# A change to a kernel

A Trainium2 kernel in raw Bass for eight cores. Each change is traced through the code before it is run; then its result is given, and at the end why.

## The inputs

From the reference program:

~~~python
kernel_name = 'mk_seq_preln_d1_jaxref_1024_6e90f3'
~~~

The reference program's inputs, by name, type and shape, before any split over the cores:

~~~text
L0_attn_x: float32 [8, 2048, 1024]
L0_attn_ln_gamma: float32 [1024]
L0_attn_ln_beta: float32 [1024]
L0_attn_light_qkv_w: float32 [1024, 1536]
L0_attn_light_out_w: float32 [512, 1024]
L0_attn_q_route_tok: float32 [1024]
L0_attn_kv_route_tok: float32 [1024]
L0_attn_heavy_gamma: float32 [1024]
L0_attn_heavy_q_w: float32 [1024, 512]
L0_attn_heavy_kv_w: float32 [8, 128, 1024]
L0_attn_heavy_null_kv: float32 [2, 8, 64]
L0_attn_heavy_out_w: float32 [512, 1024]
L0_attn_null_q_token: float32 [1024]
L0_ffn_Wg: float32 [8, 1024]
L0_ffn_W1: float32 [8, 2048, 1024]
L0_ffn_b1: float32 [8, 2048]
L0_ffn_A1: float32 [8, 16, 1024]
L0_ffn_B1: float32 [8, 2048, 16]
L0_ffn_W2: float32 [8, 1024, 2048]
L0_ffn_b2: float32 [8, 1024]
L0_ffn_A2: float32 [8, 16, 2048]
L0_ffn_B2: float32 [8, 1024, 16]
L0_ffn_W3: float32 [8, 2048, 1024]
L0_ffn_b3: float32 [8, 2048]
L0_ffn_A3: float32 [8, 16, 1024]
L0_ffn_B3: float32 [8, 2048, 16]
~~~

## The kernel

This version passes the check below. Parts that the changes do not touch are left out, as marked.

~~~python
import math
import numpy as np
import ml_dtypes
import concourse.bass as bass
import concourse.mybir as mybir
from concourse.bass_utils import run_bass_kernel_spmd
F32 = mybir.dt.float32
BF16 = mybir.dt.bfloat16
I32 = mybir.dt.int32
AF = mybir.ActivationFunctionType
ALU = mybir.AluOpType
AX = mybir.AxisListType
BF = ml_dtypes.bfloat16
# ... lines 14 to 19 stand in the diff
    pos = np.arange(2048, dtype=np.float64)[:, None] * invf[None]
    cs = np.concatenate([np.cos(pos), np.sin(pos)], axis=1).astype(np.float32)
    c["cs"] = np.ascontiguousarray(cs.reshape(16, 128, 64).transpose(1, 0, 2))
    i_idx = np.arange(128)[:, None]
    j_idx = np.arange(256)[None, :]
    ok = (j_idx - i_idx >= 0) & (j_idx - i_idx <= 128)
    m = [ok, ok & (j_idx >= 64), ok & (j_idx < 192)]
    m = [np.tile(np.where(v, 0.0, -1e30), (1, 2)) for v in m]
    c["maskb"] = np.ascontiguousarray(np.stack(m, 1).astype(BF))
    c["idbf"] = np.eye(128, dtype=BF)
    c["idf"] = np.eye(128, dtype=np.float32)
    c["ones_f"] = np.ones((128, 128), np.float32)
    c["im99"] = np.broadcast_to(np.arange(8, dtype=np.float32) - 99.0, (128, 8)).copy()
    c["tri"] = np.triu(np.ones((128, 128), np.float32), 1).astype(BF)
    c["ones_bb"] = np.ones((128, 128), BF)
    c["ebase"] = np.broadcast_to(np.arange(8, dtype=np.float32) * STR, (128, 8)).copy()
    c["epad"] = c["ebase"] + np.arange(128, dtype=np.float32)[:, None]
# ... lines 37 to 42 stand in the diff
    return c
def _host_layout(inputs):
    g = lambda k: np.ascontiguousarray(np.asarray(inputs[k], dtype=np.float32))
    L = {}
    x = np.asarray(inputs["L0_attn_x"], dtype=np.float32)
    L["_x"] = [np.ascontiguousarray(x[b]) for b in range(8)]
    L["wqkv"] = g("L0_attn_light_qkv_w")
    L["wlo"] = np.ascontiguousarray(
        g("L0_attn_light_out_w").reshape(2, 2, 2, 64, 1024).transpose(0, 2, 1, 3, 4)
        .reshape(512, 1024))
    L["whq"] = g("L0_attn_heavy_q_w")
    hkv = g("L0_attn_heavy_kv_w")
    L["wk_t"] = np.ascontiguousarray(hkv[:, 0:64, :].transpose(2, 0, 1).reshape(1024, 512))
    L["wv_t"] = np.ascontiguousarray(hkv[:, 64:128, :].transpose(2, 0, 1).reshape(1024, 512))
    L["whout"] = g("L0_attn_heavy_out_w")
    nkv = g("L0_attn_heavy_null_kv")
    nkb = np.zeros((128, 4, 8), np.float32)
    nvb = np.zeros((8, 512), np.float32)
    for h in range(8):
        nkb[64 * (h % 2):64 * (h % 2) + 64, h // 2, h] = nkv[0, h]
        nvb[h, 64 * h:64 * h + 64] = nkv[1, h]
    L["nkb"] = nkb
    L["nvb"] = nvb
    L["gb"] = np.ascontiguousarray(np.concatenate(
        [g("L0_attn_ln_gamma").reshape(8, 128).T, g("L0_attn_ln_beta").reshape(8, 128).T,
         g("L0_attn_heavy_gamma").reshape(8, 128).T], axis=1))
    L["nullq_row"] = np.ascontiguousarray(g("L0_attn_null_q_token").reshape(1, 1024))
    L["toks"] = np.ascontiguousarray(np.broadcast_to(
        np.concatenate([g("L0_attn_q_route_tok"), g("L0_attn_kv_route_tok")])[None],
        (128, 2048)))
    w1, w3, w2 = g("L0_ffn_W1"), g("L0_ffn_W3"), g("L0_ffn_W2")
    w13 = np.stack([w1, w3], 1).reshape(8, 2, 8, 2, 128, 8, 128)
    L["w13h"] = np.ascontiguousarray(w13.transpose(0, 2, 6, 3, 1, 5, 4)).reshape(8, 8, 128, 4096)
    L["w2h"] = np.ascontiguousarray(
        w2.transpose(0, 2, 1).reshape(8, 4, 4, 128, 1024).transpose(0, 1, 3, 2, 4))
    a13 = np.zeros((8, 128, 8, 64), np.float32)
    a13[..., 0:16] = g("L0_ffn_A1").transpose(0, 2, 1).reshape(8, 8, 128, 16).transpose(0, 2, 1, 3)
    a13[..., 32:48] = g("L0_ffn_A3").transpose(0, 2, 1).reshape(8, 8, 128, 16).transpose(0, 2, 1, 3)
    L["a13"] = a13
    L["b13"] = np.ascontiguousarray(np.stack(
        [g("L0_ffn_B1").transpose(0, 2, 1), g("L0_ffn_B3").transpose(0, 2, 1)], 1))
    L["a2h"] = np.ascontiguousarray(
        g("L0_ffn_A2").transpose(0, 2, 1).reshape(8, 16, 128, 16).transpose(0, 2, 1, 3))
    L["b2t"] = np.ascontiguousarray(g("L0_ffn_B2").transpose(0, 2, 1))
    bia = np.zeros((24, 2048), np.float32)
    bia[0:8] = g("L0_ffn_b1")
    bia[8:16] = g("L0_ffn_b3")
    bia[16:24, 0:1024] = g("L0_ffn_b2")
    L["bias"] = bia
    L["wgp"] = np.ascontiguousarray(g("L0_ffn_Wg").T.reshape(8, 128, 8).transpose(1, 0, 2))
    return L
class Prog:
    def __init__(self, nc):
        self.nc = nc
        self.q = {e: [] for e in ENGS}
        self.h = {e: nc.alloc_semaphore("e_" + e) for e in ENGS[:4]}
        self.n = dict.fromkeys(ENGS, 0)
        self.d = {}
    def do(self, eng, emit, *waits):
        self.n[eng] += 1
        self.q[eng].append((waits, emit, self.h[eng], 1))
        return (self.h[eng], self.n[eng])
    def dma(self, eng, name, emit, *waits):
        if name not in self.d:
            self.d[name] = [self.nc.alloc_semaphore("d_" + name), 0]
        d = self.d[name]
        d[1] += 16
        self.q[eng].append((waits, emit, d[0], 16))
        return (d[0], d[1])
    def part(self, eng, emit, *waits):
        self.q[eng].append((waits, emit, None, 0))
    def run(self, name, tails):
        with self.nc.Block(name) as blk:
            for e in ENGS:
                def body(E, ops=self.q[e], tail=tails[e]):
                    seen = {}
                    for waits, emit, h, k in ops:
                        for w in waits:
                            if w is not None and seen.get(id(w[0]), 0) < w[1]:
                                E.wait_ge(*w)
                                seen[id(w[0])] = w[1]
                        if h is None:
                            emit(E)
                        else:
                            emit(E).then_inc(h, k)
                    tail(E)
                getattr(blk, e)(body)
def build():
    nc = bass.Bass("TRN2", target_bir_lowering=False)
    dr = {}
    for nm, shp, dt in [
            ("x", (2048, 1024), F32),
            ("wqkv", (1024, 1536), F32), ("wlo", (512, 1024), F32),
            ("whq", (1024, 512), F32), ("wk_t", (1024, 512), F32),
            ("wv_t", (1024, 512), F32), ("whout", (512, 1024), F32),
            ("nkb", (128, 4, 8), F32), ("nvb", (8, 512), F32), ("gb", (128, 24), F32),
            ("nullq_row", (1, 1024), F32), ("toks", (128, 2048), F32),
            ("w13h", (8, 8, 128, 4096), F32), ("w2h", (8, 4, 128, 4, 1024), F32),
            ("a13", (8, 128, 8, 64), F32), ("b13", (8, 2, 16, 2048), F32),
            ("a2h", (8, 128, 16, 16), F32),
            ("b2t", (8, 16, 1024), F32), ("bias", (24, 2048), F32),
# ... lines 144 to 150 stand in the diff
            ("idf", (128, 128), F32), ("ones_f", (128, 128), F32)]:
        dr[nm] = nc.dram_tensor(nm, list(shp), dt, kind="ExternalInput").ap()
    out_d = nc.dram_tensor("out", [2176, 1024], F32, kind="ExternalOutput").ap()
    xg = nc.dram_tensor("xg", [8 * STR, 528], I32, kind="Internal").ap()
    bsp = nc.dram_tensor("bsp", [24, 3, 2048], BF16, kind="Internal").ap()
    xq = nc.dram_tensor("xq", [2048, RW], F32, kind="Internal").ap()
    xk = nc.dram_tensor("xk", [2048, RW], F32, kind="Internal").ap()
    hrow = nc.dram_tensor("hrow", [1025, 1024], F32, kind="Internal").ap()
    BASE = (nc.sbuf_base + 31) & ~31
    P = Prog(nc)
    def sat(name, shape, dt, a):
        n = 1
        for v in shape[1:]:
            n *= v
        assert a + n * (2 if dt == BF16 else 4) <= 212_800, name
        return nc.alloc_sbuf_tensor_at(name, list(shape), dt, offset=BASE + a)
    class Region:
        def __init__(self, a, end):
            self.a, self.end = a, end
        def __call__(self, name, shape, dt):
            t = sat(name, shape, dt, self.a)
            n = 1
            for v in shape[1:]:
                n *= v
            self.a += (n * (2 if dt == BF16 else 4) + 31) & ~31
            assert self.a <= self.end, (name, self.a, self.end)
            return t
    pall = nc.alloc_psum_tensor("pall", [128, 4096], F32)
    def bank(i, n=1):
        return pall[:, 512 * i:512 * (i + n)]
    lightT = sat("lightT", [128, 4, 2048], BF16, 0)
    rowsF = sat("rowsF", [128, 16, RW], F32, 16384)
    xT = sat("xT", [128, 8, STR], BF16, 65536)
    wqkv = sat("wqkv", [128, 8, 1536], BF16, 100352)
    lq = sat("lq", [128, 4, 2048], BF16, 124928)
    lk = sat("lk", [128, 4, STR], BF16, 141312)
    lv = sat("lv", [128, 17, 512], BF16, 158720)
    xr = [sat(f"xr{i}", [128, 1024], F32, a) for i, a in enumerate(
        [176128, 180224, 184320, 188416, 0, 4096, 8192, 12288])]
    junk_s = sat("junk_s", [128, 1024], F32, 192512)
    toks = sat("toks", [128, 2, 1024], F32, 196608)
    R = Region(204800, 212_800)
    idf = R("idf", [128, 128], F32)
    idbf = R("idbf", [128, 128], BF16)
    maskb = R("maskb", [128, 3, 512], BF16)
    gb = R("gb", [128, 24], F32)
    trib = R("trib", [128, 128], BF16)
    onb = R("onb", [128, 128], BF16)
    ones_f = R("ones_f", [128, 128], F32)
    tokf = R("tokf", [128, 2, 16], F32)
    nkb = R("nkb", [128, 4, 8], BF16)
    nvb = R("nvb", [8, 512], BF16)
    zlr = R("zlr", [1, 640], BF16)
    hidx = R("hidx", [128, 16], I32)
    Q = Region(186368, 188416)
    MV = sat("MV", [128, 16, 2], F32, 61696)
    Z = Region(61696 + 128, 65536)
    s_rc = Z("s_rc", [128, 2, 16], F32)
    bst = [Z(f"bst{i}", [128, 12], F32) for i in range(4)]
    nmean = [Z(f"nmean{i}", [128, 4], F32) for i in range(2)]
    v3 = [Z(f"v3{i}", [128, 3, 4], F32) for i in range(2)]
    l3 = [Z(f"l3{i}", [128, 3, 4], F32) for i in range(2)]
    r3 = [Z(f"r3{i}", [128, 3, 4], F32) for i in range(2)]
    nb2 = [Z(f"nb2{i}", [128, 4], F32) for i in range(2)]
    h1 = [Z(f"h1{i}", [128, 4], F32) for i in range(2)]
    h2 = [Z(f"h2{i}", [128, 4], F32) for i in range(2)]
    smx = Z("smx", [128, 2], F32)
    smT = Z("smT", [2, 4], F32)
    na = Z("na", [128, 2], F32)
    mk = Z("mk", [128, 2], F32)
    mc = Z("mc", [128, 2], F32)
    ngm = Z("ngm", [128, 2], F32)
    psm = Z("psm", [128, 2], F32)
    lnS = Z("lnS", [128, 2], F32)
    u_rc = Z("u_rc", [128, 2, 16], F32)
    e_rc = Z("e_rc", [128, 2, 16], F32)
    n_rc = Z("n_rc", [128, 2, 16], F32)
    zb = Z("zb", [128, 2, 16], F32)
    lb = Z("lb", [128, 2, 16], F32)
    eqb = Z("eqb", [128, 2, 16], BF16)
    lbb = Z("lbb", [128, 2, 16], BF16)
    selb = Z("selb", [128, 2, 16], BF16)
    sel = Z("sel", [128, 2, 16], F32)
    pw = Z("pw", [128, 2, 16], F32)
# ... lines 235 to 241 stand in the diff
    flag = Z("flag", [128, 1], I32)
    posi = Z("posi", [128, 2, 16], I32)
    xld = {}
    def xload(c, *waits):
        xld[c] = P.dma("sync", f"xr{c % 8}", lambda E: E.dma_start(
            xr[c % 8][:, :], dr["x"][128 * c:128 * c + 128, :]), *waits)
    for c in range(8):
        xload(c)
    cst = {}
    for t, nm in [(idbf, "idbf"), (gb, "gb"), (toks, "toks"), (idf, "idf")]:
        d = dr[nm]
        if nm == "toks":
            d = d.rearrange("p (r f) -> p r f", r=2)
        cst[nm] = P.dma("scalar", "c_" + nm, lambda E, t=t, d=d: E.dma_start(t[...], d))
    for t, nm in [(maskb, "maskb"), (trib, "tri"), (onb, "ones_bb"), (ones_f, "ones_f")]:
        cst[nm] = P.dma("scalar", "c_more", lambda E, t=t, nm=nm: E.dma_start(t[...], dr[nm]))
# ... lines 258 to 263 stand in the diff
    pz = P.do("gpsimd", lambda E: E.memset(xT[:, :, STR - 64:STR], 0.0))
    wl = {}
    for i, nm in enumerate("qkv"):
        wl[nm] = P.dma("gpsimd", "w" + nm, lambda E, i=i: E.dma_start(
            wqkv[:, :, 512 * i:512 * i + 512],
            dr["wqkv"][:, 512 * i:512 * i + 512].rearrange("(c p) f -> p c f", p=128)), xld[2])
    nl = P.dma("gpsimd", "nl", lambda E: E.dma_start(nkb[...], dr["nkb"]))
    nl = P.dma("gpsimd", "nl", lambda E: E.dma_start(nvb[...], dr["nvb"]))
    pzl = P.do("gpsimd", lambda E: E.memset(zlr[:, :], 0.0))
    pzr = P.do("gpsimd", lambda E: E.memset(rowsF[:, :, 576:RW], 0.0))
    kz = P.do("gpsimd", lambda E: E.memset(lk[:, :, 0:64], 0.0))
    kz = P.do("gpsimd", lambda E: E.memset(lk[:, :, STR - 64:STR], 0.0))
    V = lambda fn, *w: P.do("vector", fn, *w)
    A = lambda fn, *w: P.do("scalar", fn, *w)
    T = lambda fn, *w: P.do("tensor", fn, *w)
    G = lambda fn, *w: P.do("gpsimd", fn, *w)
    xn_t, sc_t, ev_t, st_t = {}, {}, {}, {}
    pTA = bank(0, 4).bitcast(BF16).rearrange("p (d t) -> p d t", d=8)
    EPS = 1e-5
    def moments(q):
        b = q % 2
        ag = None
        for c in range(4 * q, 4 * q + 4):
            for n in range(2):
                a = V(lambda E, c=c, n=n: E.bn_stats(
                    bst[c % 4][:, 6 * n:6 * n + 6], xr[c % 8][:, 512 * n:512 * n + 512]), xld[c],
                    ag if n == 0 else None)
            ag = V(lambda E, c=c: E.bn_aggr(MV[:, c, :], bst[c % 4][:, :]), a)
        mean, var = MV[:, 4 * q:4 * q + 4, 0], MV[:, 4 * q:4 * q + 4, 1]
        V(lambda E: E.tensor_scalar(v3[b][:, 0, :], var, EPS, None, ALU.add), ag,
          st_t.get(("h", q - 2)))
        V(lambda E: E.tensor_scalar(v3[b][:, 1, :], var, 1.0 + EPS, EPS * EPS, ALU.mult,
                                    ALU.add))
        a = V(lambda E: E.tensor_scalar(v3[b][:, 2, :], var, 1e-30, None, ALU.max))
        st_t["m", q] = V(lambda E: E.tensor_scalar(nmean[b][:, :], mean, -1.0, None, ALU.mult))
        a = A(lambda E: E.activation(l3[b][...], v3[b][...], AF.Ln), a)
        st_t["l", q] = A(lambda E: E.activation(r3[b][...], l3[b][...], AF.Exp, scale=-0.5), a)
    def roots(q):
        b = q % 2
        a = V(lambda E: E.tensor_tensor(l3[b][...], r3[b][...], r3[b][...], ALU.mult),
              st_t["l", q])
        a = V(lambda E: E.tensor_tensor(l3[b][...], l3[b][...], v3[b][...], ALU.mult), a)
        a = V(lambda E: E.tensor_scalar(l3[b][...], l3[b][...], -0.5, 1.5, ALU.mult, ALU.add), a)
        r = V(lambda E: E.tensor_tensor(r3[b][...], r3[b][...], l3[b][...], ALU.mult), a)
        st_t["r", q] = V(lambda E: E.tensor_tensor(nb2[b][:, :], nmean[b][:, :], r3[b][:, 1, :],
                                                   ALU.mult), r, st_t["m", q],
                         xn_t.get(4 * q - 5))
        a = V(lambda E: E.tensor_tensor(v3[b][...], v3[b][...], r3[b][...], ALU.mult), r)
        V(lambda E: E.tensor_tensor(h1[b][:, :], v3[b][:, 1, :], r3[b][:, 0, :], ALU.mult), a)
        a = V(lambda E: E.tensor_tensor(h2[b][:, :], v3[b][:, 0, :], r3[b][:, 2, :], ALU.mult), a)
        st_t["h", q] = V(lambda E: E.scalar_tensor_tensor(
            rowsF[:, 4 * q:4 * q + 4, 576], h2[b][:, :], 32e12, h1[b][:, :], ALU.min, ALU.mult),
            a, csl, pzr)
    def tile(c):
        q, i = divmod(c, 4)
        b = q % 2
        xn_t[c] = A(lambda E: E.activation(rowsF[:, c, 0:512].bitcast(BF16), xr[c % 8][:, :],
                                           AF.Identity, bias=nb2[b][:, i:i + 1],
                                           scale=r3[b][:, 1, i:i + 1]), st_t["r", q])
        for r in range(2):
            sc_t[c] = V(lambda E, r=r: E.scalar_tensor_tensor(
                junk_s[:, :], xr[c % 8][:, :], nmean[b][:, i:i + 1], toks[:, r, :], ALU.add,
                ALU.mult, accum_out=s_rc[:, r, c:c + 1]), cst["toks"], sc_t.get("last"),
                st_t["m", q])
            sc_t["last"] = sc_t[c]
        if c + 8 < 16:
            xload(c + 8, xn_t[c], sc_t[c])
        if i == 3:
            sc_t["q"] = V(lambda E: E.tensor_tensor(
                s_rc[:, :, 4 * q:4 * q + 4], s_rc[:, :, 4 * q:4 * q + 4],
                r3[b][:, 0, :].unsqueeze(1).to_broadcast([128, 2, 4]), ALU.mult), sc_t[c],
                st_t["r", q])
        def tr(E):
            for d in range(8):
                ins = E.transpose(pTA[:, d, 128 * i:128 * i + 128],
                                  rowsF[:, c, 64 * d:64 * d + 64].bitcast(BF16), idbf[:, :])
            return ins
        T(tr, xn_t[c], cst["idbf"], ev_t.get((q - 1, 7)))
    def evict(gq):
        tt = (P.h["tensor"], P.n["tensor"])
        for d in range(8):
            ev_t[gq, d] = A(lambda E, d=d: E.activation(
                xT[:, d, 64 + 512 * gq:64 + 512 * gq + 512], pTA[:, d, :], AF.Identity,
                bias=gb[:, 8 + d:9 + d], scale=gb[:, d:d + 1]), tt, cst["gb"])
# ... lines 348 to 362 left out
            dst, src, sc = lv[:, j, :], po, 1.0
            w.append(pz)
            w.append(ev_t[gq, 7])
        else:
            o = 0 if what == "q" else 512
            def f(E):
                for d in range(8):
                    ins = E.matmul(po, wqkv[:, d, o + 128 * j:o + 128 * j + 128],
                                   xT[:, d, 64 + 512 * gq:64 + 512 * gq + 512],
                                   start=(d == 0), stop=(d == 7))
                return ins
            if what == "q":
                dst, src, sc = lq[:, j, 512 * gq:512 * gq + 512], po, 0.125
            else:
                dst, src, sc = lk[:, j, 64 + 512 * gq:64 + 512 * gq + 512], po, 1.0
            w += [ev_t[gq, 7]]
        m = T(f, *w)
        if flip:
            rfree[b] = A(lambda E: E.activation(dst, src, AF.Copy, scale=sc), m)
        else:
            rfree[b] = V(lambda E: E.tensor_scalar(dst, src, sc, None, ALU.mult), m)
        (v_t if what == "v" else qk_t)[what, j, gq] = rfree[b]
        return rfree[b]
    RPS = bank(7)
    b7 = [None]
    def T7(fn, *w):
        return T(fn, b7[0], *w)
    def R7(eng, fn, *w):
        b7[0] = P.do(eng, fn, *w)
        return b7[0]
    steps = []
    def bc2(t):
        return t.unsqueeze(2).to_broadcast([128, 2, 16])
    logk = math.log(1152.0)
    rt = {}
    def r_max():
        a = V(lambda E: E.tensor_reduce(smx[:, :], s_rc[...], axis=AX.X, op=ALU.max), sc_t["q"])
        a = T7(lambda E: E.transpose(RPS[0:2, 0:128], smx[:, :], idf[:, :]), a, cst["idf"])
        a = R7("vector", lambda E: E.tensor_reduce(smT[:, 2:3], RPS[0:2, 0:128], axis=AX.X,
                                                   op=ALU.max), a)
        a = V(lambda E: E.tensor_scalar(smT[:, 0:2], idf[0:2, 0:2], smT[:, 2:3], None,
                                        ALU.mult), a)
        a = T7(lambda E: E.matmul(RPS[:, 128:130], ones_f[0:2, :], smT[:, 0:2],
                                  start=True, stop=True), a, more)
        a = R7("vector", lambda E: E.tensor_copy(smx[:, :], RPS[:, 128:130]), a)
        rt["na"] = V(lambda E: E.memset(na[:, :], -4.0 * (logk - math.log(2048.0))), a)
    def r_a(cur):
        inv = 1.0 / cur
        a = V(lambda E: E.tensor_tensor(mc[:, :], smx[:, :], na[:, :], ALU.min), rt["na"])
        b = V(lambda E: E.tensor_tensor(u_rc[...], s_rc[...], bc2(na[:, :]), ALU.min))
        a = V(lambda E: E.tensor_scalar(ngm[:, :], mc[:, :], -inv, None, ALU.mult), a)
        k = V(lambda E: E.tensor_scalar(mk[:, :], mc[:, :], -cur * logk, None, ALU.add), a)
        for r in range(2):
            e = A(lambda E, r=r: E.activation(e_rc[:, r, :], u_rc[:, r, :], AF.Exp,
                                              bias=ngm[:, r:r + 1], scale=inv,
                                              accum_out=psm[:, r:r + 1]), k)
        rt["e"] = e
    def r_b(cur):
        a = T7(lambda E: E.matmul(RPS[:, 256:258], ones_f[:, :], psm[:, :], start=True,
                                  stop=True), rt["e"])
        a = R7("scalar", lambda E: E.activation(lnS[:, :], RPS[:, 256:258], AF.Ln), a)
        rt["na"] = V(lambda E: E.scalar_tensor_tensor(na[:, :], lnS[:, :], cur, mk[:, :],
                                                      ALU.mult, ALU.add), a)
    cur = 4.0
    steps += [r_max]
    for it in range(19):
        cur = max(cur * 0.7, 0.03)
        steps += [lambda c=cur: r_a(c), lambda c=cur: r_b(c)]
    def count(src, tok):
        a = V(lambda E: E.tensor_reduce(okf[:, :], src, axis=AX.X, op=ALU.add), tok)
        a = T7(lambda E: E.matmul(RPS[:, 264:266], ones_f[:, :], okf[:, :], start=True,
                                  stop=True), a)
        return R7("vector", lambda E: E.tensor_copy(cnts[:, :], RPS[:, 264:266]), a)
    def r_key():
        a = V(lambda E: E.tensor_tensor(n_rc[...], bc2(na[:, :]), s_rc[...], ALU.subtract),
              rt["na"])
        a = V(lambda E: E.tensor_scalar(n_rc[...], n_rc[...], 0.0, None, ALU.max), a)
        a = V(lambda E: E.tensor_scalar(zb[...], n_rc[...], 0.0, None, ALU.is_equal), a)
        rt["c"] = count(zb[...], a)
    def r_thr():
# ... lines 443 to 450 stand in the diff
                n = [0]
                def op(ins):
# ... lines 453 to 476 stand in the diff
        T(bisect_t, fl)
        tf = bc2(thr[:, :].bitcast(F32))
        b = V(lambda E: E.tensor_tensor(lb[...], n_rc[...], tf, ALU.is_lt), a)
        rt["eq"] = V(lambda E: E.tensor_tensor(eqb[...], n_rc[...], tf, ALU.is_equal), a)
        rt["c"] = count(lb[...], b)
    def prefix(dst, src, tok):
        def f(E):
            E.matmul(dst[:, :, :], trib[:, :], src[...], start=True, stop=False,
                     skip_group_check=True)
            for c in range(15):
                ins = E.matmul(dst[:, :, c + 1:16], onb[:, :],
                               src[:, :, c].unsqueeze(2).to_broadcast([128, 2, 15 - c]),
                               start=False, stop=(c == 14), skip_group_check=True)
            return ins
        a = T7(f, tok, more)
        return R7("vector", lambda E: E.tensor_copy(pf[...], dst), a)
    PFA = RPS[:, 272:304].rearrange("p (r c) -> p r c", r=2)
    PFB = RPS[:, 304:336].rearrange("p (r c) -> p r c", r=2)
    def r_need():
        rt["p"] = prefix(PFA, eqb, rt["eq"])
        a = V(lambda E: E.tensor_scalar(need[:, :], cnts[:, :], -1.0, 1024.0, ALU.mult,
                                        ALU.add), rt["c"])
        a = V(lambda E: E.tensor_tensor(pw[...], pf[...], bc2(need[:, :]), ALU.is_lt), a, rt["p"])
        a = V(lambda E: E.tensor_tensor(pw[...], pw[...], eqb[...], ALU.mult), a)
        a = V(lambda E: E.tensor_tensor(sel[...], pw[...], lb[...], ALU.add), a)
        rt["sel"] = V(lambda E: E.tensor_copy(selb[...], sel[...]), a)
        rt["p"] = prefix(PFB, selb, rt["sel"])
    def r_pos():
        a = V(lambda E: E.scalar_tensor_tensor(pw[...], pf[...], -1.0, tokf[...], ALU.mult, ALU.add),
              rt["p"])
        a = V(lambda E: E.tensor_scalar(pw[...], pw[...], 1024.0, None, ALU.add), a)
        b = V(lambda E: E.tensor_tensor(u_rc[...], pf[...], pw[...], ALU.subtract), a)
        b = V(lambda E: E.tensor_tensor(u_rc[...], u_rc[...], sel[...], ALU.mult), b)
        rt["pos"] = V(lambda E: E.tensor_tensor(posi[...], u_rc[...], pw[...], ALU.add), b)
        b = V(lambda E: E.tensor_scalar(e_rc[:, 0, :], pf[:, 0, :], -1024.0, None, ALU.add))
        b = V(lambda E: E.tensor_tensor(e_rc[:, 0, :], e_rc[:, 0, :], sel[:, 0, :], ALU.mult), b)
        rt["hx"] = V(lambda E: E.tensor_scalar(hidx[:, :], e_rc[:, 0, :], 1024.0, None,
                                               ALU.add), b)
    steps += [r_key, r_thr, r_need, r_pos]
    done = [0]
    def feed(n=1):
        for _ in range(n):
            if done[0] < len(steps):
                steps[done[0]]()
                done[0] += 1
    todo = []
    def some(n):
        for _ in range(n):
            if todo:
                proj(*todo.pop(0))
    moments(0)
    roots(0)
    for q in range(4):
        for c in range(4 * q, 4 * q + 4):
            if q < 3 and c % 4 == 2:
                moments(q + 1)
            tile(c)
            some(2)
        if q < 3:
            roots(q + 1)
        evict(q)
        some(99)
        for j in range(4):
            for what in "qk":
                todo.append((q, what, j, True))
            todo.append((q, "v", 4 * q + j, q < 3))
    todo.append((3, "v", 16, False))
    while todo:
        some(1)
        feed(1)
    lp = [sat(f"lp{i}", [128, 1024], BF16, a) for i, a in enumerate([176128, 178176, 202752])]
    lpt = [sat(f"lpt{i}", [128, 8, 128], BF16, 180224 + 2048 * i) for i in range(2)]
    lo = [sat(f"lo{i}", [128, 512], BF16, 184320 + 1024 * i) for i in range(2)]
    lsm = [Q(f"lsm{i}", [128, 16], F32) for i in range(4)]
    lgq = (P.h["tensor"], P.n["tensor"])
    allq = [(P.h["scalar"], P.n["scalar"]), (P.h["vector"], P.n["vector"])]
    hw = {}
    hwt = [sat(f"hw{i}", [128, 8, 512], BF16, 65536 + 8192 * i) for i in range(3)]
    for i, nm in enumerate(["wk_t", "wv_t", "whq"]):
        hw[nm] = P.dma("gpsimd", "h" + nm, lambda E, i=i, nm=nm: E.dma_start(
            hwt[i][...], dr[nm].rearrange("(c p) f -> p c f", p=128)), lgq)
    wlo = sat("wlo", [128, 4, 1024], BF16, 114688)
    wlol = P.dma("gpsimd", "wlo", lambda E: E.dma_start(
        wlo[...], dr["wlo"].rearrange("(c p) f -> p c f", p=128)), lgq)
    for i, nm in enumerate(["wk_t", "wv_t", "whq"]):
        for d in range(8):
            hw[nm] = G(lambda E, i=i, d=d: E.tensor_scalar(
                hwt[i][:, d, :], hwt[i][:, d, :], gb[:, 16 + d:17 + d], None, ALU.mult), hw[nm],
                cst["gb"])
# ... lines 566 to 569 left out
    POT = RPS[:, 0:256].bitcast(BF16).rearrange("p (j q) -> p j q", j=4)
    L = {k: {} for k in ("s", "m", "e", "t", "c", "a", "o", "ot", "ev")}
    def l_scores(k):
# ... lines 573 to 589 left out
        L["m"][k] = V(lambda E: E.tensor_reduce(
            nm[:, 0:4], sp.rearrange("p (h j) -> p h j", h=4), axis=AX.X, op=ALU.max,
# ... lines 592 to 606 left out
    def l_av(k):
# ... lines 608 to 620 left out
        L["o"][k] = V(lambda E: E.tensor_tensor(
            lo[i % 2][:, 256 * g:256 * g + 256].rearrange("p (h d) -> p h d", h=4),
            PO[:, 256 * g:256 * g + 256].rearrange("p (h d) -> p h d", h=4),
            nm[:, 8:12].unsqueeze(2).to_broadcast([128, 4, 64]), ALU.mult), r, L["a"][k],
# ... lines 625 to 645 left out
    for c in range(16):
        for r, dst in enumerate([xk, xq]):
            sct = P.dma("gpsimd", f"sc{r}", lambda E, c=c, r=r, dst=dst: E.indirect_dma_start(
                out=dst, out_offset=bass.IndirectOffsetOnAxis(
                    ap=posi[:, 1 - r, c:c + 1], axis=0),
# ... lines 651 to 664 left out
    X = {k: {} for k in ("ld", "t", "c", "p", "a", "b", "q", "qt", "ev", "v")}
# ... lines 666 to 668 left out
    def h_load(u):
        isq, j = divmod(u, 8)
        src = xq if isq else xk
        X["ld"][u] = P.dma("sync", f"xrow{u % 3}", lambda E: E.dma_start(
            xrow[u % 3][:, :], src[128 * j:128 * j + 128, :]), scq if isq else sck,
            X["q"].get(u - 3), X["t"].get(u - 3), X["v"].get(u - 3))
    def h_turn(u):
# ... lines 676 to 681 left out
        X["t"][u] = T(f, X["ld"][u], X["c"].get(u - 2), L["c"][31])
        X["c"][u] = A(lambda E: E.copy(xcT[u % 2][...], pt), X["t"][u], X["p"].get(u - 2))
    def h_mm(u, w):
# ... lines 685 to 691 left out
        return b, T(f, X["c"][u], prf[b], w[1])
    def h_proj(u):
        isq, j = divmod(u, 8)
        b, m = h_mm(u, (hwt[2], hw["whq"]) if isq else (hwt[0], hw["wk_t"]))
        X["p"][u] = m
        row = xrow[u % 3]
        ps = bank(b).rearrange("p (h s d) -> p h s d", h=8, s=2)
        cos = row[:, 512:544].unsqueeze(1).to_broadcast([128, 8, 32])
        sin = row[:, 544:576].unsqueeze(1).to_broadcast([128, 8, 32])
        hs = row[:, 576:577]
        if isq:
            s = V(lambda E: E.tensor_scalar(hsq[u % 2][:, :], row[:, 576:577], 0.125, None,
                                            ALU.mult), X["ld"][u])
# ... lines 705 to 707 left out
        for i in range(2):
            V(lambda E, i=i: E.scalar_tensor_tensor(ra[:, :, i, :], ps[:, :, i, :], hs, cos,
                                                    ALU.mult, ALU.mult),
              m, s, X["ld"][u], X["q"].get(u - 1))
# ... lines 712 to 716 left out
        V(lambda E: E.tensor_tensor(qv[:, :, 0, :], ra[:, :, 0, :], rb[:, :, 0, :],
                                    ALU.subtract), prf[b], X["qt"].get(u - 2))
        X["q"][u] = V(lambda E: E.tensor_tensor(qv[:, :, 1, :], ra[:, :, 1, :], rb[:, :, 1, :],
                                                ALU.add))
        if not isq:
            b, m = h_mm(u, (hwt[1], hw["wv_t"]))
            X["p"][u] = m
            X["v"][u] = prf[b] = A(lambda E, b=b: E.activation(
                hv[:, j, :], bank(b), AF.Copy, scale=row[:, 576:577]), m, X["ld"][u], scq)
    def h_back(u):
# ... lines 727 to 735 left out
        X["qt"][u] = T(f, X["q"][u], X["ev"].get(u - 1), L["o"][31])
        X["ev"][u] = A(lambda E: E.copy(dst, po), X["qt"][u], scq)
# ... lines 738 to 751 left out
    t = P.dma("sync", "c_bias", lambda E: E.dma_start(bia[:, :], dr["bias"]), L["s"][31])
    for i in range(3):
        t = G(lambda E, i=i: E.tensor_copy(bh[i][:, :], bia[:, :]), t)
        bspd = P.dma("sync", "bsp", lambda E, i=i: E.dma_start(bsp[:, i, :], bh[i][:, :]), t)
# ... lines 756 to 759 left out
    whol = P.dma("gpsimd", "who", lambda E: E.dma_start(
        whout[...], dr["whout"].rearrange("(c p) f -> p c f", p=128)), hend)
# ... lines 762 to 775 left out
    def m_scores(k):
# ... lines 777 to 779 left out
        if h == 0:
# ... lines 781 to 785 left out
            m = T7(f, *([X["ev"][15], X["ev"][7], nl] if q == 0 else []))
# ... lines 787 to 797 left out
        M["s"][k] = T(f, S2f[b], *([(P.h["vector"], H["v0"]), X["v"][7]] if k < 2 else []))
        a = V(lambda E: E.tensor_reduce(sm[:, 8 + h:9 + h], sp, axis=AX.X, op=ALU.max,
# ... lines 800 to 807 left out
    def m_null(q):
# ... lines 809 to 813 left out
        a = V(lambda E: E.tensor_tensor(sm[:, 48:56], sm[:, 40:48], sm[:, 24:32], ALU.add),
# ... lines 815 to 821 left out
    def m_turn(k):
# ... lines 823 to 827 left out
        M["t"][k] = T(f, M["e"][k], M["c"].get(k - 2), X["c"][15] if k < 2 else None)
# ... lines 829 to 833 left out
    def m_av(k):
# ... lines 835 to 844 left out
        M["a"][k] = T(f, M["c"][k], M["o"].get(q - 1) if h == 0 else None,
                      pzl, X["ev"][15])
        if h == 7:
# ... lines 848 to 850 left out
            M["o"][q] = V(lambda E: E.tensor_tensor(
                lo[q % 2][:, :].rearrange("p (h d) -> p h d", h=8),
                PO.rearrange("p (h d) -> p h d", h=8),
                sm[:, 56:64].unsqueeze(2).to_broadcast([128, 8, 64]), ALU.mult),
# ... lines 855 to 864 left out
    def m_rows(q):
# ... lines 866 to 880 left out
        M["st"][q] = P.dma("sync", f"hst{q % 3}", lambda E: E.dma_start(
# ... lines 882 to 899 left out
    rows = sat("rows", [128, 16, 528], I32, 16384)
# ... lines 901 to 906 left out
    yst = [sat(f"yst{i}", [128, 1024], F32, a) for i, a in enumerate([55296, 59392, 184320])]
    w13 = [sat(f"w13_{i}", [128, 2, 2, 8, 128], BF16, a) for i, a in enumerate(
        [65536 + 8192 * j for j in range(6)] + [196608, 147456])]
    w2s = sat("w2s", [128, 16, 1024], BF16, 114688)
    xst = sat("xst", [128, 5, 512], I32, 155648)
# ... lines 912 to 916 left out
    xst9 = F("xst9", [128, 512], I32)
# ... lines 918 to 922 left out
    meta = [F(f"meta{i}", [128, 9, 9], I32) for i in range(2)]
    meta9 = F("meta9", [128, 9], I32)
    ntile = F("ntile", [128, 8], I32)
    idx = F("idx", [128, 2, 16], I32)
    pidx = F("pidx", [128, 8], I32)
# ... lines 928 to 951 left out
    gtk = GA("gtk", [128, 16], I32)
    im99 = GA("im99", [128, 8], F32)
    zrow = GA("zrow", [128, 528], I32)
# ... lines 955 to 963 left out
    def load_small(E, e):
        b = b123s[e % 2]
        E.dma_start(a13s[e % 2][...], dr["a13"][e]).then_inc(sA[e % 2], 16)
        for i in range(2):
            E.dma_start(b[32 * i:32 * i + 16, :], dr["b13"][e, i]).then_inc(sB[e % 2], 16)
            E.dma_start(b[32 * i + 16:32 * i + 19, :], bsp[8 * i + e]).then_inc(sB[e % 2], 16)
        E.dma_start(b[64:80, 0:1024], dr["b2t"][e]).then_inc(sB[e % 2], 16)
        E.dma_start(b[80:83, 0:1024], bsp[16 + e, :, 0:1024]).then_inc(sB[e % 2], 16)
        E.dma_start(a2s[e % 2][...], dr["a2h"][e]).then_inc(sB[e % 2], 16)
    def load_pair(E, e, p):
        E.dma_start(w13[p][...].rearrange("p a b c f -> p (a b c f)"),
                    dr["w13h"][e, p]).then_inc(sP[p], 16)
    def load_down(E, e):
        for i in range(4):
            E.dma_start(w2s[:, 4 * i:4 * i + 4, :], dr["w2h"][e, i]).then_inc(sW2, 16)
# ... lines 979 to 981 left out
    P.part("gpsimd", first_weights, hend, X["ev"][15], X["q"][15], X["v"][7], X["qt"][15])
    P.part("gpsimd", lambda E: load_small(E, 0), bspd)
    sdg = {}
    for t, d in [(wgs[...], dr["wgp"]), (ebas[:, :], dr["ebase"]), (run8[:, :], dr["ebase"]),
                 (tcm[:, :], dr["tcmp"]), (pcol[:, :], dr["epad"]),
                 (gtk[:, :], dr["tokid"]), (im99[:, :], dr["im99"])]:
        gc = P.dma("sync", "c_gate", lambda E, t=t, d=d: E.dma_start(t, d), *mend)
    zz = V(lambda E: E.memset(zrow[:, :].bitcast(F32), 0.0), *mend)
    zp = P.dma("sync", "c_pad", lambda E: E.dma_start(zrow[:, 520:521], dr["padid"]), zz)
# ... lines 991 to 994 left out
    def wgsum(E):
        for d in range(8):
            ins = E.matmul(PWG, ones_f[:, :], wgs[:, d, :], start=(d == 0), stop=(d == 7))
# ... lines 998 to 1002 left out
    def e_load(c):
        k = c % 3
        W["ld"][c] = P.dma("sync", f"xt{k}", lambda E: E.dma_start(
            xtk[k][:, :], dr["x"][128 * c:128 * c + 128, :]), W["x1"].get(c - 3), bspd,
                           *mend)
        W["g"][c] = P.dma("gpsimd", f"hg{k}", lambda E: E.indirect_dma_start(
            out=xtk[k][:, :], out_offset=None, in_=hrow,
            in_offset=bass.IndirectOffsetOnAxis(ap=hidx[:, c:c + 1], axis=0),
            compute_op=ALU.add), W["ld"][c], rt["hx"], *hdone)
    def e_proj(c):
        py = PY[c % 2]
# ... lines 1014 to 1023 left out
        W["x1"][c] = V(lambda E: E.scalar_tensor_tensor(
            x1r[k][:, :], py, 1.0, xtk[k][:, :], ALU.mult, ALU.add), m, W["g"][c],
            W["st"].get(c - 3), W["t"].get(c - 3), W["xl"].get(c - 3))
        W["st"][c] = P.dma("sync", f"so{k}", lambda E: E.dma_start(
# ... lines 1028 to 1033 left out
        a = V(lambda E: E.tensor_scalar(rst[:, c:c + 1], gmv[:, c, 1:2], 1e-5, None, ALU.add), a)
# ... lines 1035 to 1061 left out
    def bce(col):
        return col.unsqueeze(2).to_broadcast([128, 4, 8])
    def bcc(row):
        return row.unsqueeze(1).to_broadcast([128, 4, 8])
# ... lines 1066 to 1073 left out
    def gating(g):
# ... lines 1075 to 1081 left out
        C(lambda E: E.tensor_reduce(mx, lg[...], axis=AX.X, op=ALU.max))
        a = C(lambda E: E.tensor_tensor(lg[...], lg[...], bce(mx), ALU.subtract))
        a = A(lambda E: E.activation(pr[...], lg[...], AF.Exp), a)
        C(lambda E: E.tensor_reduce(sme, pr[...], axis=AX.X, op=ALU.add), a)
        C(lambda E: E.reciprocal(sme, sme))
        C(lambda E: E.tensor_tensor(pr[...], pr[...], bce(sme), ALU.mult))
        def top(src, m, oh):
            C(lambda E: E.tensor_reduce(m, src[...], axis=AX.X, op=ALU.max))
            C(lambda E: E.tensor_tensor(t1[...], src[...], bce(m), ALU.is_equal))
            C(lambda E: E.tensor_tensor(t1[...], t1[...], bcc(im99[:, :]), ALU.mult))
            C(lambda E: E.tensor_reduce(mx, t1[...], axis=AX.X, op=ALU.min))
            C(lambda E: E.tensor_tensor(oh[...], bcc(im99[:, :]), bce(mx), ALU.is_equal))
        top(pr, m1, oh1)
        C(lambda E: E.scalar_tensor_tensor(t2[...], oh1[...], -2.0, pr[...], ALU.mult, ALU.add))
        top(t2, m2, oh2)
        b = C(lambda E: E.tensor_tensor(gsel[...], oh1[...], oh2[...], ALU.add), gat["run"])
        def prefix2(E):
            E.matmul(PPX[:, 0:4, :], trib[:, :], gsel[...], start=True, stop=False,
                     skip_group_check=True)
            for c in range(4):
                ins = E.matmul(PPX[:, c + 1:5, :], onb[:, :],
                               gsel[:, c, :].unsqueeze(1).to_broadcast([128, 4 - c, 8]),
# ... lines 1104 to 1107 left out
        C(lambda E: E.tensor_tensor(t1[...], oh1[...], oh2[...], ALU.add))
        C(lambda E: E.tensor_tensor(t1[...], t1[...], pr[...], ALU.mult))
        C(lambda E: E.tensor_tensor(mx, m1, m2, ALU.add))
        C(lambda E: E.reciprocal(mx, mx))
        C(lambda E: E.tensor_tensor(rowsf[:, cs, 512:520], t1[...], bce(mx), ALU.mult))
        C(lambda E: E.tensor_tensor(t1[...], ppx[:, 0:4, :], bcc(run8[:, :]), ALU.add), p)
        C(lambda E: E.tensor_tensor(t2[...], t1[...], oh1[...], ALU.mult))
        C(lambda E: E.tensor_reduce(s1, t2[...], axis=AX.X, op=ALU.add))
        C(lambda E: E.tensor_tensor(t2[...], t1[...], oh2[...], ALU.mult))
        C(lambda E: E.tensor_reduce(s2, t2[...], axis=AX.X, op=ALU.add))
        C(lambda E: E.tensor_copy(idx[:, 0, cs], s1))
        ix = C(lambda E: E.tensor_copy(idx[:, 1, cs], s2))
        gat["run"] = C(lambda E: E.tensor_tensor(run8[:, :], run8[:, :], ppx[:, 4, :], ALU.add))
        for c in range(4 * g, 4 * g + 4):
            for k in range(2):
                gat["sct"] = P.dma("gpsimd", "sct", lambda E, c=c, k=k: E.indirect_dma_start(
                    out=xg, out_offset=bass.IndirectOffsetOnAxis(
                        ap=idx[:, k, c:c + 1], axis=0),
# ... lines 1126 to 1143 left out
    px = C(lambda E: E.tensor_tensor(pidx[:, :], cnt[:, :], pcol[:, :], ALU.add))
    C(lambda E: E.tensor_tensor(cmpt[...], cnt[:, :].unsqueeze(2).to_broadcast([128, 8, 32]),
                                tcm[:, :].unsqueeze(1).to_broadcast([128, 8, 32]), ALU.is_gt))
    C(lambda E: E.tensor_reduce(cnt[:, :], cmpt[...], axis=AX.X, op=ALU.add))
    nt_t = C(lambda E: E.tensor_copy(ntile[:, :], cnt[:, :]))
    for e in range(8):
        gat["sct"] = P.dma("gpsimd", "sct", lambda E, e=e: E.indirect_dma_start(
            out=xg, out_offset=bass.IndirectOffsetOnAxis(ap=pidx[:, e:e + 1], axis=0),
# ... lines 1152 to 1297 left out
    def rare_pool(E, e, m):
        def body(r):
# ... lines 1300 to 1307 left out
            E.indirect_dma_start(
                out=out_d, out_offset=bass.IndirectOffsetOnAxis(ap=meta9[:, 8:9], axis=0),
                in_=yst[0][:, :], in_offset=None, compute_op=ALU.add).then_inc(sRs[e], 16)
# ... lines 1311 to 1329 left out
    def turns(v, c):
        ch = chunks(v)
        end = ch[c][0] + ch[c][1]
        return [t for t, (o, _) in enumerate(tiles(v)) if o < end and o >= (
# ... lines 1334 to 1411 left out
    def up_pe(E, e, v):
        ch = chunks(v)
        nk = len(ch)
        for hc in range(16):
            if hc == 0:
                E.wait_ge(sB[e % 2], 112 * (e // 2 + 1))
            for c, (o, w) in enumerate(ch):
# ... lines 1419 to 1466 left out
    def down_pe(E, e, v, soon):
# ... lines 1468 to 1472 left out
        for t, (o, w) in enumerate(tl):
# ... lines 1474 to 1491 left out
    def down_act(E, e, v, soon):
        E.wait_ge(sM[e], 16)
        tl = tiles(v)
        for t, (o, w) in enumerate(tl):
# ... lines 1496 to 1502 left out
    def down_dve(E, e, v, soon):
# ... lines 1504 to 1507 left out
        for t, (o, w) in enumerate(tl):
# ... lines 1509 to 1515 left out
    def stretches(g, E, nts, none, body, rare):
        n = [0]
        def choose(e, locs=()):
            for i, u in enumerate(VS):
# ... lines 1520 to 1576 left out
    def pool_prog(E):
# ... lines 1578 to 1589 left out
        def body(e, u, soon):
# ... lines 1591 to 1604 left out
            for t, (o, w) in enumerate(tiles(u)):
                E.wait_ge(aY, CAP * e + t + 1)
                E.wait_ge(dY, CAP * e + t + 1)
                E.indirect_dma_start(
                    out=out_d, out_offset=bass.IndirectOffsetOnAxis(
                        ap=meta[e % 2][0:w, t, 8:9], axis=0),
                    in_=yst[t % 3][0:w, :], in_offset=None,
                    compute_op=ALU.add).then_inc(sS[e][t % 3], 16)
# ... lines 1613 to 1650 left out
def kernel(**inputs):
# ... lines 1652 to 1657 left out
    static = {k: np.ascontiguousarray(v) for k, v in L.items()}
    for k, v in CON.items():
        static[k] = np.ascontiguousarray(v)
# ... lines 1661 to 1666 left out
    out = np.stack([np.ascontiguousarray(np.asarray(r["out"])[0:2048])
                    for r in res.results])
    return out
~~~

## The check

Each version is built for the chip and then run in the instruction-level simulator with its race detector on. The run must end, and the outputs must be finite and agree with the reference within bounds. A version can fail by a data race, a semaphore race, a deadlock, NaN or inf, wrong values, a read of memory that it has not written, or a refusal by the build. The simulator fills memory that was never written with NaN and refuses most reads of bytes that still belong to an earlier tile.

## Change 1, to the kernel above

~~~diff
--- before.py
+++ after.py
@@ -14,6 +14,7 @@
 ENGS = ("tensor", "vector", "scalar", "gpsimd", "sync")
 STR = 2176
 RW = 580
+DIGITS = [28, 24, 20, 16, 12, 8, 4, 0]
 def _host_constants():
     c = {}
     invf = 1.0 / 10000.0 ** (np.arange(0, 64, 2, dtype=np.float64) / 64)
@@ -37,6 +38,9 @@
     c["tcmp"] = np.broadcast_to(np.arange(32, dtype=np.float32) * 64.0, (128, 32)).copy()
     c["tcmp"][:, 0] = -1.0
     tok = np.arange(16)[None, :] * 128 + np.arange(128)[:, None]
+    dig = np.arange(1, 16, dtype=np.int64)[None, :] << np.array(DIGITS)[:, None]
+    dig[0, 7:] = 0x7F800000
+    c["dig"] = np.ascontiguousarray(np.broadcast_to(dig.astype(np.int32), (128, 8, 15)))
     c["tokid"] = tok.astype(np.int32)
     c["tokf"] = np.tile(tok.astype(np.float32), (1, 2))
     c["padid"] = (2048 + np.arange(128)[:, None]).astype(np.int32)
@@ -144,7 +148,7 @@
             ("wgp", (128, 8, 8), F32), ("tri", (128, 128), BF16),
             ("ones_bb", (128, 128), BF16), ("ebase", (128, 8), F32),
             ("epad", (128, 8), F32), ("tcmp", (128, 32), F32),
-            ("tokid", (128, 16), I32), ("tokf", (128, 32), F32),
+            ("tokid", (128, 16), I32), ("dig", (128, 8, 15), I32), ("tokf", (128, 32), F32),
             ("padid", (128, 1), I32),
             ("cs", (128, 16, 64), F32), ("maskb", (128, 3, 512), BF16),
             ("im99", (128, 8), F32), ("idbf", (128, 128), BF16),
@@ -235,7 +239,10 @@
     cnts = Z("cnts", [128, 2], F32)
     pf = Z("pf", [128, 2, 16], F32)
     thr = Z("thr", [128, 2], I32)
-    cand = Z("cand", [128, 2], I32)
+    cand = Z("cand", [128, 2, 15], I32)
+    cge = sat("cge", [128, 2, 15, 16], BF16, 196608)
+    ckf = Z("ckf", [128, 2, 15], F32)
+    dig = Z("dig", [128, 8, 15], I32)
     okf = Z("okf", [128, 2], F32)
     oki = Z("oki", [128, 2], I32)
     need = Z("need", [128, 2], F32)
@@ -258,6 +265,7 @@
     cst["tokf"] = P.dma("scalar", "c_more", lambda E: E.dma_start(
         tokf[...], dr["tokf"].rearrange("p (r c) -> p r c", r=2)))
     more = cst["tokf"]
+    cst["dig"] = P.dma("scalar", "c_dig", lambda E: E.dma_start(dig[...], dr["dig"]))
     csl = P.dma("scalar", "c_cs", lambda E: E.dma_start(rowsF[:, :, 512:576], dr["cs"]))
     hn = P.dma("scalar", "hn", lambda E: E.dma_start(hrow[1024:1025, :], dr["nullq_row"]))
     pz = P.do("gpsimd", lambda E: E.memset(xT[:, :, 0:64], 0.0))
@@ -443,8 +451,9 @@
         a = V(lambda E: E.memset(thr[:, :], 0), rt["c"])
         a = V(lambda E: E.tensor_reduce(need[:, 0:1], cnts[:, :], axis=AX.X, op=ALU.min), a)
         a = V(lambda E: E.tensor_scalar(need[:, 1:2], need[:, 0:1], 1024.0, None, ALU.is_lt), a)
-        fl = V(lambda E: E.tensor_copy(flag[:, :], need[:, 1:2]), a)
+        fl = V(lambda E: E.tensor_copy(flag[:, :], need[:, 1:2]), a, cst["dig"])
         bis = [nc.alloc_semaphore("bis_v"), nc.alloc_semaphore("bis_t")]
+        CPS = RPS[:, 272:302].rearrange("p (r j) -> p r j", r=2)
         def bisect_v(E):
             v = E.value_load(flag[0:1, 0:1])
             with E.If(v > 0):
@@ -453,24 +462,29 @@
                     ins.then_inc(bis[0], 1)
                     n[0] += 1
                     E.wait_ge(bis[0], n[0])
-                for k in range(31):
-                    bit = 30 - k
-                    op(E.tensor_scalar(cand[:, :], thr[:, :], 1 << bit, None, ALU.bitwise_or))
-                    op(E.tensor_tensor(lb[...], n_rc[...], bc2(cand[:, :].bitcast(F32)),
-                                       ALU.is_lt))
-                    op(E.tensor_reduce(okf[:, :], lb[...], axis=AX.X, op=ALU.add))
+                for k, bit in enumerate(DIGITS):
+                    op(E.tensor_tensor(cand[...], thr[:, :].unsqueeze(2).to_broadcast([128, 2, 15]),
+                                       dig[:, k, :].unsqueeze(1).to_broadcast([128, 2, 15]),
+                                       ALU.bitwise_or))
+                    op(E.tensor_tensor(
+                        cge[...], n_rc[...].unsqueeze(2).to_broadcast([128, 2, 15, 16]),
+                        cand[...].bitcast(F32).unsqueeze(3).to_broadcast([128, 2, 15, 16]),
+                        ALU.is_ge))
+                    op(E.tensor_reduce(ckf[...], cge[...], axis=AX.X, op=ALU.add))
                     E.wait_ge(bis[1], k + 1)
-                    op(E.tensor_scalar(okf[:, :], RPS[:, 264:266], 1024.0, float(1 << bit),
-                                       ALU.is_lt, ALU.mult))
+                    op(E.tensor_scalar(ckf[...], CPS, 1024.0, float(1 << bit),
+                                       ALU.is_gt, ALU.mult))
+                    op(E.tensor_reduce(okf[:, :], ckf[...], axis=AX.X, op=ALU.add))
                     op(E.tensor_copy(oki[:, :], okf[:, :]))
                     op(E.tensor_tensor(thr[:, :], thr[:, :], oki[:, :], ALU.bitwise_or))
             return E.nop()
         def bisect_t(E):
             v = E.value_load(flag[0:1, 0:1])
             with E.If(v > 0):
-                for k in range(31):
-                    E.wait_ge(bis[0], 6 * k + 3)
-                    E.matmul(RPS[:, 264:266], ones_f[:, :], okf[:, :], start=True,
+                for k in range(len(DIGITS)):
+                    E.wait_ge(bis[0], 7 * k + 3)
+                    E.matmul(RPS[:, 272:302], ones_f[:, :],
+                             ckf[...].rearrange("p r j -> p (r j)"), start=True,
                              stop=True).then_inc(bis[1], 1)
             return E.nop()
         a = R7("vector", bisect_v, fl)
~~~

### Trace

1. The hunks, in order.
- `DIGITS`: eight shifts, 28 down to 0.
- Host constant `dig` (128, 8, 15) int32: `j << bit` for j = 1..15, row 0 entries 7..14 replaced by `0x7F800000`.
- DRAM input `dig`, I32.
- Region `Z`: `cand` grows to [128, 2, 15]; `ckf` and `dig` are new. `cge` BF16 [128, 2, 15, 16] is placed by `sat` at 196608.
- DMA `c_dig` on the scalar queue, own semaphore.
- `fl` also waits on `cst["dig"]`; `CPS` is `RPS[:, 272:302]` in bank 7.
- `bisect_v`: 8 trips of 7 ops, semaphores `bis[0]`, `bis[1]`.
- `bisect_t`: 8 matmuls of 30 columns, waiting on `bis[0] >= 7 * k + 3`.

2. Does `Z` still fit? It runs from 61824 to 65536, 3712 bytes, each tensor rounded to 32. Printed tensors: `s_rc` 128; `bst` 4×64 = 256; `nmean` 64; `v3`, `l3`, `r3` 3×128 = 384; `nb2`, `h1`, `h2` 192; eight small ones (`smx` to `lnS`) 256; `u_rc`, `e_rc`, `n_rc`, `zb`, `lb` 640; `eqb`, `lbb`, `selb` 192; `sel`, `pw` 256. That is 2368. Then `cnts` 32, `pf` 128, `thr` 32, `cand` 128, `ckf` 128, `dig` 480, `okf` 32, `oki` 32, `need` 32, `flag` 32, `posi` 128, together 1184. The total is 3552, under 3712.

3. Does the early `dig` DMA collide with anything? `rowsF` ends at 16384 + 16×580×4 = 53504, `MV` ends at 61824, `xT` starts at 65536. The bytes are `dig`'s alone in this phase. The later `yst[1]` at 59392..63488 and tensors in left-out lines reuse `Z` as they already did for the other `Z` names. The first read is in `bisect_v`, queued with wait `fl`, and `fl` itself waits on `cst["dig"]` at 16. The completed DMA therefore precedes the read.

4. `cge` aliases other names. It takes 960 bytes, 196608..197568. `toks` starts at the same address. Its last readers are the VectorE `scalar_tensor_tensor` ops `sc_t[c]`, chained through `sc_t.get("last")` into `sc_t["q"]`. `r_max` waits on that token, and the chain `rt["na"]`, `r_key`, `rt["c"]`, `fl` follows by semaphores, so `toks` is dead before the first `cge` write. `cge` is fully written by `is_ge` before `tensor_reduce` reads it, with an `op` wait between. `lp[2]` sits at 202752, clear of it. `w13[6]` is at 196608; its load stands in the Pool queue behind `first_weights`, which waits on `X["q"][15]`, a VectorE token issued far after `r_pos`, which depends on `thr`. Lines 656 to 668, 738 to 775 and 901 to 963 hold further placements that are left out.

5. Semaphore counts on `bis`. Per trip VectorE increments 7 times: `cand` (7k+1), `cge` (7k+2), `ckf` reduce (7k+3), `ckf` from `CPS` (7k+4), `okf` (7k+5), `oki` (7k+6), `thr` (7k+7). TensorE waits for 3 at k=0, 10 at k=1, 31 at k=4, 52 at k=7, each the reduce into `ckf`. VectorE cannot go past 7k+3 before `E.wait_ge(bis[1], k + 1)`, so each TensorE wait is met by exactly one increment. The final values are 56 and 8. No cycle forms: every wait has its producer earlier in the ping-pong.

6. Hazards on `ckf` and `CPS` inside the loop. The matmul reads `ckf`; VectorE overwrites it with `tensor_scalar(ckf, CPS, ...)` only after `bis[1] >= k + 1`, an increment attached to the matmul. The Trainium skill, "PSUM — Partial Sum Buffer", states that an engine-attached increment fires on completion. Matmul k+1 overwrites `CPS` after 7(k+1)+3, later than the read at 7k+4. Bank 7 never has two engines at once within the loop.

7. Bank 7 before and after the loop. Before: `count(zb)` ends in `R7` copying `RPS[:, 264:266]`, token `rt["c"]`, which the `thr` memset waits on, ahead of `fl`. After: columns 272..301 overlap `PFA` (272..303). `count(lb)` uses `T7`, which waits on `b7[0]`, the closing `nop` of `bisect_v`. A `nop` increment is not a completion signal, but every engine op before it was already awaited by `E.wait_ge(bis[0], n[0])`, so all `CPS` reads are done. In `prefix`, the first matmul has `start=True` over all of `PFA`, overwriting the leftover counts. When the branch is skipped, nothing reads `CPS`, `cand` or `ckf`.

8. `lb` is no longer written inside the loop. It is written afterwards by `tensor_tensor(lb, n_rc, tf, is_lt)` before `count(lb)` reads it, so its first read has a writer.

9. The arithmetic. Old test per bit: count(n < cand) < 1024. New test: count(n >= cand) > 1024. The sum over 128 partitions × 16 is 2048, so the new test equals count(n < cand) < 1024 for non-NaN values. The test is monotone in j, so the number of passing candidates is the largest passing digit d, and the sum of d copies of `float(1 << bit)` is d << bit, exact in fp32.
- k=0: j = 1..7 give 0x10000000..0x70000000, finite floats. Entries 7..14 are +inf; no finite `n_rc` is >= inf, so the count is 0 and they fail. At most 7<<28 reaches `oki`, below 2^31.
- k=1: a NaN pattern needs top nibble 7 in `thr`, meaning over 1024 values of `n_rc` above 1e29; scores do not reach that.
- k=4: `cand = thr | j << 12`, with those bits of `thr` still zero.
- k=7: bits 0..3 finish the 31 bits. The result is the same greatest pattern as before.
`cge` holds 0 or 1, exact in BF16, summed into F32 `ckf` up to 16.

10. The +inf values. They live as I32 in `dig` and `cand` and are read once as an F32 view by `is_ge`, whose output is 0 or 1. No float tensor is written with inf. Whether the simulator objects to an inf operand read through a bitcast, the Trainium skill does not say. This matters only when `flag` is set.

11. Operand legality. `bitwise_or` as `tensor_tensor` on three I32 operands runs in raw-bit mode, which the Trainium skill, "DVE: scalar operands, raw-bit mode, write accounting and state across instructions", calls exact on the 32-bit lane. The `is_ge` operands have partition plus three free dims, with zero steps for broadcasts, all in SBUF from partition 0, so no quadrant mismatch arises. The `CPS` read is one PSUM input. The matmul is fp32 by fp32 with 30 contiguous columns inside one bank.

12. Weighing. Space fits with 160 bytes spare, the counts on `bis` match, and the threshold is unchanged. No fault is certain on any schedule. The riskiest new access is the `cge` write over `toks`, closed by `r_max` waiting on `sc_t["q"]` and the token chain to `fl`. The residual risks are a complaint about the inf operand and an unseen placement at 196608. The version should pass.

Verdict before the run: it passes the check (chance of passing: 80 in 100).

### Result

The version produced NaN or inf.

~~~text
NonfiniteError: cand_113 has 32768 nonfinite elements, 53.333333333333336%
~~~

## Trying a fix

Step 10 left open whether an inf operand is accepted; the run refuses it. The operand `cand[...].bitcast(F32)`, broadcast over 16, has 128 × 2 × 15 × 16 = 61440 elements. The message's 32768 are 128 × 2 × 8 × 16, or 8/15 = 53.33%: entries 7..14 at k = 0, where `thr` is zero and `cand` equals row 0 of `dig`. The change set this off with `dig[0, 7:] = 0x7F800000`, the bits of +inf. That `is_ge` needs finite sentinels that no value of `n_rc` reaches. 0x7F7FFFFF, the largest finite fp32, keeps those eight entries failing. Mending the host row leaves the loop and its counts alone. Rows 1..7 hold no sentinel; a non-finite pattern there would need 7 in the top nibble of `thr`, a threshold above 1e29.

~~~diff
--- before.py
+++ after.py
@@ -40,5 +40,5 @@
     tok = np.arange(16)[None, :] * 128 + np.arange(128)[:, None]
     dig = np.arange(1, 16, dtype=np.int64)[None, :] << np.array(DIGITS)[:, None]
-    dig[0, 7:] = 0x7F800000
+    dig[0, 7:] = 0x7F7FFFFF
     c["dig"] = np.ascontiguousarray(np.broadcast_to(dig.astype(np.int32), (128, 8, 15)))
     c["tokid"] = tok.astype(np.int32)
~~~

At k = 0 all fifteen candidates are now finite, and the eight sentinels still count 0 against 1024, so `oki` stays at most 7 << 28 and the threshold is unchanged. No size, wait or semaphore count moves. The first read of `cand` stopped the old run, so later trips, `CPS` and the placement of `cge` at 196608 were not yet exercised after it; a hidden fault there is the remaining risk. Chance of passing: 88 in 100.

The patched version passed the check.

The run confirms the replaced host pattern: the check passes, without a run on a chip. The patch removes the inf that the check refuses. The compares give the same results as with inf, so it quiets the check without mending anything a chip is shown to get wrong. All eight digits, the loop and its waits stay, and no order is added. The eight sentinels compare as before for every `n_rc` below the largest finite fp32, so nothing of the change is given up. The pass shows no fault at 196608 in this run.

## Why change 1 failed

The rule comes from the message: a float operand that a VectorE instruction reads is refused if it contains inf, even as input to a compare whose output is 0 or 1. The I32 write into `cand` is not what is refused; the F32 view that `is_ge` reads is. In the earlier kernel the same bitcast read was safe because `thr | 1 << bit` starts at `1 << 30`, which is 2.0, and stayed finite for these inputs.

Likely only the checker objects, since the code feeds the inf to nothing but a compare; the chip case is not run.

The trace in hindsight. Step 10 stood on the fault and let it go: "No float tensor is written with inf." It left open whether floats that are only read are checked. The stated check fails a version by "NaN or inf", and the printed `cand[...].bitcast(F32)` makes the pattern a float operand. "This matters only when `flag` is set" was not followed up, although the guarded loop is the whole subject of the change. Step 12 ranked the point as residual under "No fault is certain on any schedule", which is false: whenever the branch is taken, the compare at k = 0 reads the eight infs, on every schedule.

The top nibble of 7 that step 9 names at k=1 is needed but not enough there: the largest candidate is `0x7F000000`, still finite, so a non-finite pattern from `thr` could first appear at k=2. The sum of step 2 (3552 of 3712) and the counts of step 5 recount correctly. The other residual risk, `cge` at 196608, stands unchanged in the patched version, which passed.

To carry over. When a change adds integer constants that are later read through `bitcast(F32)`, decode each pattern as a float, and treat an inf or NaN sentinel as a failure of this simulator's check even if it only feeds a compare. Assume a data-dependent branch holding the changed code is taken unless the inputs show otherwise.
